# Dense packing of the 496 field pairs into 248 units per pass, with mixed factor tiles and step-level scheduling

A Trainium2 kernel in raw Bass, reviewed for correctness before it was run.

## The reference

~~~python
import numpy as np
import jax
import jax.numpy as jnp
def _softmax(x, axis=-1):
    return jax.nn.softmax(x, axis=axis)
def _gelu(x):
    return jax.nn.gelu(x, approximate=True)
def _silu(x):
    return jax.nn.silu(x)
def _sigmoid(x):
    return jax.nn.sigmoid(x)
def _layernorm(x, axis=-1, eps=1e-05):
    m = jnp.mean(x, axis=axis, keepdims=True)
    v = jnp.var(x, axis=axis, keepdims=True)
    return (x - m) / jnp.sqrt(v + eps)
def _scatter_add(tgt, idx, src, axis=0):
    return tgt.at[idx].add(src)
def _segment_sum(src, seg, n):
    return jax.ops.segment_sum(src, seg, n)
kernel_name = 'mk_dlrm_tower_d1_rec_r8_578936'
def setup_inputs(seed: int=0):
    np.random.seed(seed)
    _w = jnp.asarray
    def _rec_inputs():
        import jax
        import jax.numpy as jnp
        _tk = jax.random.key(seed)
        dense_ctx = jax.random.normal(jax.random.fold_in(_tk, 190), (1024, 16), jnp.float32)
        ids = jnp.stack([jax.random.randint(jax.random.fold_in(_tk, 200 + f), (1024,), 0, v, jnp.int32) for f, v in enumerate([1250, 125000, 12500, 12500, 1250, 1000, 1000, 125000, 1000, 125000, 12500, 1250, 1250, 1250, 1000, 12500, 1000, 1250, 1250, 1250, 1000, 1250, 1000, 1000, 12500, 1000, 1250, 12500, 1000, 1250, 1000, 1000])], axis=1)
        tbl_0 = 0.05 * jax.random.normal(jax.random.fold_in(_tk, 500 + 0), (1250, 64), jnp.float32)
        tbl_1 = 0.05 * jax.random.normal(jax.random.fold_in(_tk, 500 + 1), (125000, 64), jnp.float32)
        tbl_2 = 0.05 * jax.random.normal(jax.random.fold_in(_tk, 500 + 2), (12500, 64), jnp.float32)
        tbl_3 = 0.05 * jax.random.normal(jax.random.fold_in(_tk, 500 + 3), (12500, 64), jnp.float32)
        tbl_4 = 0.05 * jax.random.normal(jax.random.fold_in(_tk, 500 + 4), (1250, 64), jnp.float32)
        tbl_5 = 0.05 * jax.random.normal(jax.random.fold_in(_tk, 500 + 5), (1000, 64), jnp.float32)
        tbl_6 = 0.05 * jax.random.normal(jax.random.fold_in(_tk, 500 + 6), (1000, 64), jnp.float32)
        tbl_7 = 0.05 * jax.random.normal(jax.random.fold_in(_tk, 500 + 7), (125000, 64), jnp.float32)
        tbl_8 = 0.05 * jax.random.normal(jax.random.fold_in(_tk, 500 + 8), (1000, 64), jnp.float32)
        tbl_9 = 0.05 * jax.random.normal(jax.random.fold_in(_tk, 500 + 9), (125000, 64), jnp.float32)
        tbl_10 = 0.05 * jax.random.normal(jax.random.fold_in(_tk, 500 + 10), (12500, 64), jnp.float32)
        tbl_11 = 0.05 * jax.random.normal(jax.random.fold_in(_tk, 500 + 11), (1250, 64), jnp.float32)
        tbl_12 = 0.05 * jax.random.normal(jax.random.fold_in(_tk, 500 + 12), (1250, 64), jnp.float32)
        tbl_13 = 0.05 * jax.random.normal(jax.random.fold_in(_tk, 500 + 13), (1250, 64), jnp.float32)
        tbl_14 = 0.05 * jax.random.normal(jax.random.fold_in(_tk, 500 + 14), (1000, 64), jnp.float32)
        tbl_15 = 0.05 * jax.random.normal(jax.random.fold_in(_tk, 500 + 15), (12500, 64), jnp.float32)
        tbl_16 = 0.05 * jax.random.normal(jax.random.fold_in(_tk, 500 + 16), (1000, 64), jnp.float32)
        tbl_17 = 0.05 * jax.random.normal(jax.random.fold_in(_tk, 500 + 17), (1250, 64), jnp.float32)
        tbl_18 = 0.05 * jax.random.normal(jax.random.fold_in(_tk, 500 + 18), (1250, 64), jnp.float32)
        tbl_19 = 0.05 * jax.random.normal(jax.random.fold_in(_tk, 500 + 19), (1250, 64), jnp.float32)
        tbl_20 = 0.05 * jax.random.normal(jax.random.fold_in(_tk, 500 + 20), (1000, 64), jnp.float32)
        tbl_21 = 0.05 * jax.random.normal(jax.random.fold_in(_tk, 500 + 21), (1250, 64), jnp.float32)
        tbl_22 = 0.05 * jax.random.normal(jax.random.fold_in(_tk, 500 + 22), (1000, 64), jnp.float32)
        tbl_23 = 0.05 * jax.random.normal(jax.random.fold_in(_tk, 500 + 23), (1000, 64), jnp.float32)
        tbl_24 = 0.05 * jax.random.normal(jax.random.fold_in(_tk, 500 + 24), (12500, 64), jnp.float32)
        tbl_25 = 0.05 * jax.random.normal(jax.random.fold_in(_tk, 500 + 25), (1000, 64), jnp.float32)
        tbl_26 = 0.05 * jax.random.normal(jax.random.fold_in(_tk, 500 + 26), (1250, 64), jnp.float32)
        tbl_27 = 0.05 * jax.random.normal(jax.random.fold_in(_tk, 500 + 27), (12500, 64), jnp.float32)
        tbl_28 = 0.05 * jax.random.normal(jax.random.fold_in(_tk, 500 + 28), (1000, 64), jnp.float32)
        tbl_29 = 0.05 * jax.random.normal(jax.random.fold_in(_tk, 500 + 29), (1250, 64), jnp.float32)
        tbl_30 = 0.05 * jax.random.normal(jax.random.fold_in(_tk, 500 + 30), (1000, 64), jnp.float32)
        tbl_31 = 0.05 * jax.random.normal(jax.random.fold_in(_tk, 500 + 31), (1000, 64), jnp.float32)
        _rk = jax.random.fold_in(_tk, 7)
        W_top1 = 0.0606339 * jax.random.normal(jax.random.fold_in(_tk, 801), (272, 512), jnp.float32)
        W_top2 = 0.0441942 * jax.random.normal(jax.random.fold_in(_tk, 802), (512, 256), jnp.float32)
        W_top3 = 0.0625 * jax.random.normal(jax.random.fold_in(_tk, 803), (256, 1), jnp.float32)
        b_top1 = jnp.zeros((512,), jnp.float32)
        b_top2 = jnp.zeros((256,), jnp.float32)
        return (dense_ctx, ids, tbl_0, tbl_1, tbl_2, tbl_3, tbl_4, tbl_5, tbl_6, tbl_7, tbl_8, tbl_9, tbl_10, tbl_11, tbl_12, tbl_13, tbl_14, tbl_15, tbl_16, tbl_17, tbl_18, tbl_19, tbl_20, tbl_21, tbl_22, tbl_23, tbl_24, tbl_25, tbl_26, tbl_27, tbl_28, tbl_29, tbl_30, tbl_31, W_top1, b_top1, W_top2, b_top2, W_top3)
    dense_ctx, ids, tbl_0, tbl_1, tbl_2, tbl_3, tbl_4, tbl_5, tbl_6, tbl_7, tbl_8, tbl_9, tbl_10, tbl_11, tbl_12, tbl_13, tbl_14, tbl_15, tbl_16, tbl_17, tbl_18, tbl_19, tbl_20, tbl_21, tbl_22, tbl_23, tbl_24, tbl_25, tbl_26, tbl_27, tbl_28, tbl_29, tbl_30, tbl_31, W_top1, b_top1, W_top2, b_top2, W_top3 = _rec_inputs()
    def _L0_rec_setup():
        import jax, jax.numpy as jnp
        import numpy as np
        EMB_DIM = 64
        NUM_FIELDS = 32
        NUM_PAIRS = NUM_FIELDS * (NUM_FIELDS - 1) // 2
        D1 = 256
        BATCH = 256
        key = jax.random.key(seed)
        k1, k2, k3 = jax.random.split(key, 3)
        feat_emb = jax.random.normal(k1, (BATCH, NUM_FIELDS, EMB_DIM), dtype=jnp.float32)
        lim_k = float(np.sqrt(6.0 / (EMB_DIM + EMB_DIM)))
        kernel = jax.random.uniform(k2, (EMB_DIM, NUM_PAIRS, EMB_DIM), minval=-lim_k, maxval=lim_k, dtype=jnp.float32)
        lim_w = float(np.sqrt(6.0 / (NUM_PAIRS + D1)))
        W = jax.random.uniform(k3, (D1, NUM_PAIRS), minval=-lim_w, maxval=lim_w, dtype=jnp.float32)
        b = jnp.zeros((D1,), dtype=jnp.float32)
        return {'feat_emb': feat_emb, 'kernel': kernel, 'W': W, 'b': b}
    _L0_rec_all = _L0_rec_setup()
    _L0_rec_in = {k: v for k, v in _L0_rec_all.items() if k in ('kernel', 'W', 'b')}
    del _L0_rec_all
    return {'dense_ctx': dense_ctx, 'ids': ids, 'tbl_0': tbl_0, 'tbl_1': tbl_1, 'tbl_2': tbl_2, 'tbl_3': tbl_3, 'tbl_4': tbl_4, 'tbl_5': tbl_5, 'tbl_6': tbl_6, 'tbl_7': tbl_7, 'tbl_8': tbl_8, 'tbl_9': tbl_9, 'tbl_10': tbl_10, 'tbl_11': tbl_11, 'tbl_12': tbl_12, 'tbl_13': tbl_13, 'tbl_14': tbl_14, 'tbl_15': tbl_15, 'tbl_16': tbl_16, 'tbl_17': tbl_17, 'tbl_18': tbl_18, 'tbl_19': tbl_19, 'tbl_20': tbl_20, 'tbl_21': tbl_21, 'tbl_22': tbl_22, 'tbl_23': tbl_23, 'tbl_24': tbl_24, 'tbl_25': tbl_25, 'tbl_26': tbl_26, 'tbl_27': tbl_27, 'tbl_28': tbl_28, 'tbl_29': tbl_29, 'tbl_30': tbl_30, 'tbl_31': tbl_31, 'W_top1': W_top1, 'b_top1': b_top1, 'W_top2': W_top2, 'b_top2': b_top2, 'W_top3': W_top3, 'L0_rec_kernel': _L0_rec_in['kernel'], 'L0_rec_W': _L0_rec_in['W'], 'L0_rec_b': _L0_rec_in['b']}
def reference(dense_ctx, ids, tbl_0, tbl_1, tbl_2, tbl_3, tbl_4, tbl_5, tbl_6, tbl_7, tbl_8, tbl_9, tbl_10, tbl_11, tbl_12, tbl_13, tbl_14, tbl_15, tbl_16, tbl_17, tbl_18, tbl_19, tbl_20, tbl_21, tbl_22, tbl_23, tbl_24, tbl_25, tbl_26, tbl_27, tbl_28, tbl_29, tbl_30, tbl_31, W_top1, b_top1, W_top2, b_top2, W_top3, L0_rec_kernel, L0_rec_W, L0_rec_b):
    import jax
    import jax.numpy as jnp
    def _L0_rec_ref(feat_emb, kernel, W, b):
        import jax, jax.numpy as jnp
        import numpy as np
        EMB_DIM = 64
        NUM_FIELDS = 32
        NUM_PAIRS = NUM_FIELDS * (NUM_FIELDS - 1) // 2
        D1 = 256
        BATCH = 256
        num_fields = feat_emb.shape[1]
        rows, cols = np.triu_indices(num_fields, k=1)
        p = feat_emb[:, rows, :]
        q = feat_emb[:, cols, :]
        pij = jnp.einsum('bpe,dpe,bpd->bp', p, kernel, q)
        return pij @ W.T + b
    e = jnp.stack([tbl_0[ids[:, 0]], tbl_1[ids[:, 1]], tbl_2[ids[:, 2]], tbl_3[ids[:, 3]], tbl_4[ids[:, 4]], tbl_5[ids[:, 5]], tbl_6[ids[:, 6]], tbl_7[ids[:, 7]], tbl_8[ids[:, 8]], tbl_9[ids[:, 9]], tbl_10[ids[:, 10]], tbl_11[ids[:, 11]], tbl_12[ids[:, 12]], tbl_13[ids[:, 13]], tbl_14[ids[:, 14]], tbl_15[ids[:, 15]], tbl_16[ids[:, 16]], tbl_17[ids[:, 17]], tbl_18[ids[:, 18]], tbl_19[ids[:, 19]], tbl_20[ids[:, 20]], tbl_21[ids[:, 21]], tbl_22[ids[:, 22]], tbl_23[ids[:, 23]], tbl_24[ids[:, 24]], tbl_25[ids[:, 25]], tbl_26[ids[:, 26]], tbl_27[ids[:, 27]], tbl_28[ids[:, 28]], tbl_29[ids[:, 29]], tbl_30[ids[:, 30]], tbl_31[ids[:, 31]]], axis=1)
    z = _L0_rec_ref(e, L0_rec_kernel, L0_rec_W, L0_rec_b)
    z = z.reshape(z.shape[0], -1)
    h = jnp.concatenate([z, dense_ctx], axis=1)
    h = jnp.maximum(h @ W_top1 + b_top1, 0.0)
    h = jnp.maximum(h @ W_top2 + b_top2, 0.0)
    y = h @ W_top3
    return y
_drawn_inputs = setup_inputs
def setup_inputs(seed=0):
    import zlib
    import numpy as np
    out = dict(_drawn_inputs(seed))
    spreads = {'b_top1': (0.0, 0.1), 'b_top2': (0.0, 0.1), 'L0_rec_b': (0.0, 0.1)}
    factors = {'tbl_0': 3.415,
     'tbl_1': 3.217,
     'tbl_2': 3.405,
     'tbl_3': 3.231,
     'tbl_4': 3.594,
     'tbl_5': 3.265,
     'tbl_6': 3.116,
     'tbl_7': 3.077,
     'tbl_8': 3.344,
     'tbl_9': 2.946,
     'tbl_10': 3.409,
     'tbl_11': 3.097,
     'tbl_12': 3.148,
     'tbl_13': 3.492,
     'tbl_14': 3.197,
     'tbl_15': 3.256,
     'tbl_16': 3.382,
     'tbl_17': 3.08,
     'tbl_18': 3.412,
     'tbl_19': 2.936,
     'tbl_20': 3.023,
     'tbl_21': 3.476,
     'tbl_22': 3.531,
     'tbl_23': 3.113,
     'tbl_24': 3.219,
     'tbl_25': 3.124,
     'tbl_26': 3.24,
     'tbl_27': 3.385,
     'tbl_28': 3.569,
     'tbl_29': 3.36,
     'tbl_30': 3.25,
     'tbl_31': 3.29}
    for name, (base, spread) in spreads.items():
        noise = np.random.default_rng([zlib.crc32(name.encode()), seed]).standard_normal(out[name].shape)
        drawn = base * np.exp(spread * noise) if base else spread * noise
        out[name] = jnp.asarray(drawn.astype(out[name].dtype))
    for name, factor in factors.items():
        out[name] = (out[name] * factor).astype(out[name].dtype)
    return out
~~~

## The kernel before

This version passed the check below.

~~~python
import numpy as np
import concourse.bass as bass
from concourse import mybir
from contextlib import ExitStack
F32 = mybir.dt.float32
F32R = mybir.dt.float32r
I32 = mybir.dt.int32
ALU = mybir.AluOpType
ACT = mybir.ActivationFunctionType
FIELDS, DIM, BATCH, DENSE = 32, 64, 1024, 16
P = 128
ROWS = 512
PASSES = BATCH // ROWS
BT = ROWS // P
BLOCKS = FIELDS // 2
NBLOCKS = PASSES * BLOCKS
UNITS = BLOCKS * BLOCKS
STEPS = UNITS // 2
NSTEPS = PASSES * STEPS
QUADS = STEPS // 2
NQUADS = PASSES * QUADS
CHUNK = 16
CHUNKS = UNITS // CHUNK
QUAD_UNITS = 4
KSLOTS = 8
BUFS = 3
AHEAD = 2
K_AHEAD = 3
XSLOTS = 6
EARLY = 10
Q_UNITS = 64
QUARTERS = UNITS // Q_UNITS
Q_QUADS = Q_UNITS // QUAD_UNITS
C_OUT, H1, H2 = 256, 512, 256
PAIR_ROWS = QUARTERS * P
def pass_units():
    units = []
    for n in range(BLOCKS):
        if n % 2:
            units += [(2 * n - 1, n - 1), (2 * n + 1, n)]
        for m in range(n):
            units += [(2 * n + 1, m), (2 * n, m)]
    return units
PASS_UNITS = pass_units()
def unit_pairs(unit):
    j, m = unit
    return [(i, j) if i < j else None for i in (2 * m, 2 * m + 1)]
def pij_row(w, half):
    q, v = w // Q_UNITS, w % Q_UNITS
    return P * q + 32 * (v % 4) + 2 * (v // 4) + half
FREE_ROWS = [divmod(pij_row(2 * s, 1), P) for s in range(STEPS) if unit_pairs(PASS_UNITS[2 * s])[1] is None]
assert 2 * len(FREE_ROWS) == DENSE
def quad_block(k):
    units = PASS_UNITS[QUAD_UNITS * (k % QUADS):QUAD_UNITS * (k % QUADS + 1)]
    return k // QUADS * BLOCKS + max(j // 2 for j, _ in units)
def block_places():
    first, last = {}, {}
    for k in range(NQUADS):
        for j, _ in PASS_UNITS[QUAD_UNITS * (k % QUADS):QUAD_UNITS * (k % QUADS + 1)]:
            b = k // QUADS * BLOCKS + j // 2
            first.setdefault(b, k)
            last[b] = k
    places = {1: 0}
    for b in range(AHEAD, NBLOCKS):
        places[b] = places[b - 1] + 3
        if b < BLOCKS:
            places[b] = min(places[b], max(b - 1, first[b] - 1))
        if b >= XSLOTS:
            places[b] = max(places[b], last[b - XSLOTS] + 1)
        if (places[b] + 2) % Q_QUADS <= 2:
            end = places[b] + 2 - (places[b] + 2) % Q_QUADS
            places[b] = end + 1 if end + 1 <= first[b] - 3 else end - 3
        assert places[b] <= first[b]
    return {b: places[b] for b in range(AHEAD, NBLOCKS)}
BLOCK_PLACES = block_places()
assert len(set(BLOCK_PLACES.values())) == len(BLOCK_PLACES)
BLOCK_AT = {k: b for b, k in BLOCK_PLACES.items()}
STARTUP = [("k", 0), ("k", 1), ("x", 0), ("k", 2), ("x", 1)]
CHUNK_AT = {max(CHUNK // QUAD_UNITS * (c - K_AHEAD) - 3, 0): c for c in range(K_AHEAD, CHUNKS)}
def build(nc, dense_t, ids, tables, w_pair, b_pair, w1, b1, w2, b2, w3, kraw, ident_in, sel_in, out):
    k_scratch = nc.dram_tensor("k_split", (CHUNKS, 2, 2, DIM, 1024), F32, kind="Internal").ap()
    ctx = ExitStack()
    with ctx:
        def sb(name, shape, dt=F32):
            return ctx.enter_context(nc.sbuf_tensor(name, shape, dt))
        def sem(name):
            return ctx.enter_context(nc.semaphore(name))
        xt = sb("xt", [P, NBLOCKS * ROWS])
        xr = sb("xr", [P, XSLOTS, 2, 2, ROWS], F32R)
        gathered = [sb(f"gathered{i}", [P, BT, P]) for i in range(2)]
        xsplit = [sb(f"xsplit{i}", [P, 2, ROWS], F32R) for i in range(2)]
        kslot = [sb(f"kslot{i}", [P, QUAD_UNITS, P], F32R) for i in range(KSLOTS)]
        ksplit = [sb(f"ksplit{i}", [P, 2, 1024]) for i in range(2)]
        prod = sb("prod", [P, 4, 2, ROWS])
        pij_sb = [sb(f"pij{p}", [P, QUARTERS, ROWS]) for p in range(PASSES)]
        w_eff = sb("w_eff", [P, QUARTERS, H1])
        b_eff = sb("b_eff", [P, H1 // P])
        b1_sb = sb("b1_sb", [P, H1 // P])
        bp_sb = sb("bp_sb", [P, C_OUT // P])
        ident = sb("ident", [P, P])
        sel = sb("sel", [P, 62])
        idx = sb("idx", [P, BATCH // P, FIELDS], I32)
        def part_of(start, rows, cols):
            return xt[0:rows, start:start + cols], start + cols
        second = BLOCKS * ROWS
        wp_sb, at = part_of(second, P, 2 * PAIR_ROWS)
        w1_sb, at = part_of(at, P, 2 * H1)
        wp_sb = wp_sb.rearrange("p (c n) -> p c n", c=2)
        w1_sb = w1_sb.rearrange("p (c n) -> p c n", c=2)
        assert at <= second + 4 * ROWS
        w2_sb, at = part_of(0, P, 4 * H2)
        w2_sb = w2_sb.rearrange("p (c n) -> p c n", c=4)
        w3_sb, at = part_of(at, P, 2)
        b2_sb, at = part_of(at, P, 2)
        TOWER_LOADS = 3
        h1_sb = [xt[:, second + 4 * p * ROWS:second + 4 * (p + 1) * ROWS].rearrange("p (c n) -> p c n", c=4)
                 for p in range(PASSES)]
        h2_sb = [xt[:, second + (8 + 2 * p) * ROWS:second + (10 + 2 * p) * ROWS].rearrange("p (c n) -> p c n", c=2)
                 for p in range(PASSES)]
        y_sb = ksplit[0][0:1, 0, 0:BATCH]
        t_ps = ctx.enter_context(nc.psum_tensor("t_ps", [P, BUFS, 2, ROWS], F32))
        acc = ctx.enter_context(nc.psum_tensor("acc", [P, ROWS], F32))
        tp = ctx.enter_context(nc.psum_tensor("tp", [P, ROWS], F32))
        banks = [t_ps[:, i // 2, i % 2, :] for i in range(2 * BUFS)]
        consts_in = sem("consts_in")
        idx_in = sem("idx_in")
        w_in = sem("w_in")
        block_in = [sem(f"block_in{i}") for i in range(2)]
        transposed = sem("transposed")
        x_hi_done = sem("x_hi_done")
        x_lo_done = sem("x_lo_done")
        x_odd_ready = sem("x_odd_ready")
        x_even_early = sem("x_even_early")
        x_even_ready = sem("x_even_ready")
        kraw_in = [sem(f"kraw_in{i}") for i in range(2)]
        k_hi_done = sem("k_hi_done")
        k_lo_done = sem("k_lo_done")
        k_stored = [sem(f"k_stored{i}") for i in range(2)]
        kslot_in = [sem(f"kslot_in{i}") for i in range(KSLOTS)]
        t_ready = sem("t_ready")
        prod_ready = sem("prod_ready")
        summed = sem("summed")
        pij_ready = sem("pij_ready")
        w_eff_mm = sem("w_eff_mm")
        w_eff_done = sem("w_eff_done")
        w_eff_in = sem("w_eff_in")
        dense_in = [sem(f"dense_in{p}") for p in range(PASSES)]
        tower_in = sem("tower_in")
        mm_done = sem("mm_done")
        act_done = sem("act_done")
        out_done = sem("out_done")
        block = ctx.enter_context(nc.Block())
        @block.sync
        def _(sp):
            def load_raw(c):
                sp.dma_start(ksplit[c % 2][:, 1, :], kraw[c, :, :]).then_inc(kraw_in[c % 2], 16)
            def store_split(c):
                sp.wait_ge(k_lo_done, c + 1)
                for a in range(2):
                    sp.dma_start(k_scratch[c, a, :, :, :].rearrange("s d x -> d s x"),
                                 ksplit[c % 2][64 * a:64 * a + 64, :, :]).then_inc(k_stored[c % 2], 16)
            def load_next_raw(c):
                sp.wait_ge(k_stored[c % 2], 32 * (c // 2 + 1))
                if c + 2 < CHUNKS:
                    load_raw(c + 2)
            def load_slot(k):
                c, v = k % QUADS * QUAD_UNITS // CHUNK, k * QUAD_UNITS % CHUNK
                src = k_scratch[c, v // 8, :, :, P * (v % 8):P * (v % 8 + QUAD_UNITS)]
                sp.dma_start(kslot[k % KSLOTS][:].rearrange("p u n -> p (u n)").bitcast(F32),
                             src.rearrange("s d x -> (s d) x")).then_inc(kslot_in[k % KSLOTS], 16)
            def load_dense(p):
                sp.wait_ge(pij_ready, QUARTERS * (p + 1))
                for i, (q, r) in enumerate(FREE_ROWS):
                    sp.dma_start(pij_sb[p][r:r + 33:32, q, :],
                                 dense_t[2 * i:2 * i + 2, p * ROWS:(p + 1) * ROWS]).then_inc(dense_in[p], 16)
            sp.dma_start(idx[:], ids.rearrange("(t p) f -> p t f", p=P)).then_inc(idx_in, 16)
            load_raw(0)
            load_raw(1)
            sp.dma_start(ident[:], ident_in).then_inc(consts_in, 16)
            sp.dma_start(sel[:], sel_in).then_inc(consts_in, 16)
            for dst, src in ((wp_sb, w_pair.rearrange("(c p) n -> p c n", p=P)),
                             (w1_sb, w1[0:C_OUT, :].rearrange("(c p) n -> p c n", p=P)),
                             (bp_sb[:], b_pair), (b1_sb[:], b1)):
                sp.dma_start(dst, src).then_inc(w_in, 16)
            for c in range(K_AHEAD):
                store_split(c)
                load_next_raw(c)
                if c < 2:
                    for k in range(CHUNK // QUAD_UNITS * c, CHUNK // QUAD_UNITS * (c + 1)):
                        load_slot(k)
            for k in range(NQUADS):
                if k - 3 in CHUNK_AT:
                    store_split(CHUNK_AT[k - 3])
                if k - 4 in CHUNK_AT:
                    load_next_raw(CHUNK_AT[k - 4])
                if k + KSLOTS < NQUADS:
                    sp.wait_ge(t_ready, 2 * k + 2)
                    load_slot(k + KSLOTS)
                if k == 2 * Q_QUADS:
                    sp.wait_ge(w_eff_done, 1)
                    for i, (q, r) in enumerate(FREE_ROWS):
                        sp.dma_start(w_eff[r:r + 33:32, q, :],
                                     w1[C_OUT + 2 * i:C_OUT + 2 * i + 2, :]).then_inc(w_eff_in, 16)
                if k == QUADS + 6:
                    load_dense(0)
                if k == QUADS + 4:
                    sp.wait_ge(prod_ready, STEPS)
                    for dst, src in ((w2_sb, w2.rearrange("(c p) n -> p c n", p=P)), (w3_sb, w3), (b2_sb, b2)):
                        sp.dma_start(dst, src).then_inc(tower_in, 16)
            load_dense(PASSES - 1)
            sp.wait_ge(act_done, PASSES * (4 + 2 + 1))
            sp.dma_start(out, y_sb).then_inc(out_done, 16)
            sp.wait_ge(out_done, 16)
        @block.gpsimd
        def _(pool):
            pool.wait_ge(idx_in, 16)
            for b in range(NBLOCKS):
                p, n = b // BLOCKS, b % BLOCKS
                if b >= 2:
                    pool.wait_ge(transposed, b - 1)
                for t in range(BT):
                    for half in range(2):
                        f = 2 * n + half
                        pool.indirect_dma_start(
                            out=gathered[b % 2][:, t, DIM * half:DIM * (half + 1)], out_offset=None,
                            in_=tables[f],
                            in_offset=bass.IndirectOffsetOnAxis(ap=idx[:, p * BT + t, f:f + 1], axis=0),
                        ).then_inc(block_in[b % 2], 16)
        @block.tensor
        def _(pe):
            def transpose_block(b):
                pe.wait_ge(block_in[b % 2], P * (b // 2 + 1))
                if b:
                    pe.wait_ge(x_hi_done, b)
                for t in range(BT):
                    mm = pe.transpose(tp[:, t * P:(t + 1) * P], gathered[b % 2][:, t, :], ident[:])
                mm.then_inc(transposed, 1)
            def fold_weights(quarters):
                for m in quarters:
                    for c in range(2):
                        pe.matmul(banks[m], wp_sb[:, c, P * m:P * (m + 1)], w1_sb[:, c, :],
                                  start=(c == 0), stop=(c == 1))
            def fold_bias():
                for m in range(H1 // P):
                    for c in range(2):
                        mm = pe.matmul(banks[4][:, m:m + 1], w1_sb[:, c, P * m:P * (m + 1)], bp_sb[:, c:c + 1],
                                       start=(c == 0), stop=(c == 1))
                mm.then_inc(w_eff_mm, 1)
            seen = {}
            def products(k):
                pe.wait_ge(kslot_in[k % KSLOTS], 16 * (k // KSLOTS + 1))
                for s in (2 * k, 2 * k + 1):
                    if s % 2 or s < 2 * BUFS:
                        if s >= BUFS:
                            pe.wait_ge(prod_ready, s - BUFS + 1)
                    for h in range(2):
                        w = 2 * s + h
                        j, m = PASS_UNITS[w % UNITS]
                        b = w // UNITS * BLOCKS + j // 2
                        if b > seen.get(j % 2, -1):
                            seen[j % 2] = b
                            if j % 2:
                                pe.wait_ge(x_odd_ready, b + 1)
                            elif b < EARLY:
                                pe.wait_ge(x_even_early, b + 1)
                            else:
                                pe.wait_ge(x_even_ready, b - EARLY + 1)
                        for part in range(2):
                            mm = pe.matmul(t_ps[:, s % BUFS, h, :], kslot[k % KSLOTS][:, w % QUAD_UNITS, :],
                                           xr[:, b % XSLOTS, j % 2, part, :], start=(part == 0), stop=(part == 1))
                    mm.then_inc(t_ready, 1)
            def sum_over_e(k):
                c = k % (Q_UNITS // QUAD_UNITS)
                if k and c == 0:
                    pe.wait_ge(pij_ready, k * QUAD_UNITS // Q_UNITS)
                pe.wait_ge(prod_ready, 2 * k + 2)
                for g in range(QUAD_UNITS):
                    mm = pe.matmul(acc[32 * g:32 * g + 32, :], sel[:, 30 - 2 * c:62 - 2 * c],
                                   prod[:, 2 * (k % 2) + g // 2, g % 2, :],
                                   start=(c == 0), stop=(c == Q_UNITS // QUAD_UNITS - 1))
                mm.then_inc(summed, 1)
            pe.wait_ge(consts_in, 32)
            pe.wait_ge(w_in, 64)
            fold_weights(range(0, 3))
            transpose_block(0)
            fold_weights(range(3, QUARTERS))
            fold_bias()
            transpose_block(1)
            pe.wait_ge(w_eff_done, 1)
            for k in range(NQUADS):
                if k in BLOCK_AT:
                    transpose_block(BLOCK_AT[k])
                products(k)
                if k:
                    sum_over_e(k - 1)
            sum_over_e(NQUADS - 1)
            count = [0]
            def layer_bank(terms):
                n = count[0]
                count[0] += 1
                if n >= len(banks):
                    pe.wait_ge(act_done, n - len(banks) + 1)
                for k, (w, x) in enumerate(terms):
                    mm = pe.matmul(banks[n % len(banks)], w, x, start=(k == 0), stop=(k == len(terms) - 1))
                mm.then_inc(mm_done, 1)
            pe.wait_ge(tower_in, 16 * TOWER_LOADS)
            pe.wait_ge(w_eff_in, 16 * len(FREE_ROWS))
            for p in range(PASSES):
                pe.wait_ge(pij_ready, QUARTERS * (p + 1))
                pe.wait_ge(dense_in[p], 16 * len(FREE_ROWS))
                for m in range(4):
                    layer_bank([(w_eff[:, c, P * m:P * (m + 1)], pij_sb[p][:, c, :]) for c in range(QUARTERS)])
            for p in range(PASSES):
                pe.wait_ge(act_done, 4 * p + 4)
                for m in range(2):
                    layer_bank([(w2_sb[:, c, P * m:P * (m + 1)], h1_sb[p][:, c, :]) for c in range(4)])
            pe.wait_ge(act_done, PASSES * (4 + 2))
            for c in range(2):
                for p in range(PASSES):
                    mm = pe.matmul(banks[p][32 * p:32 * p + 1, :], w3_sb[:, c:c + 1], h2_sb[p][:, c, :],
                                   start=(c == 0), stop=(c == 1))
            mm.then_inc(mm_done, 1)
        @block.vector
        def _(dve):
            def split_k(c):
                dve.wait_ge(k_hi_done, c + 1)
                nc.vector.tensor_tensor(ksplit[c % 2][:, 1, :].bitcast(F32R), ksplit[c % 2][:, 1, :],
                                        ksplit[c % 2][:, 0, :], ALU.subtract).then_inc(k_lo_done, 1)
            def split_x(b):
                dve.wait_ge(x_hi_done, b + 1)
                nc.vector.tensor_tensor(xsplit[b % 2][:, 1, :], xt[:, b * ROWS:(b + 1) * ROWS],
                                        xsplit[b % 2][:, 0, :].bitcast(F32), ALU.subtract).then_inc(x_lo_done, 1)
                if b < EARLY:
                    dve.wait_ge(x_lo_done, b + 1)
                    for half in range(2):
                        last = nc.vector.tensor_copy(xr[64 * half:64 * half + 64, b % XSLOTS, 0, :, :],
                                                     xsplit[b % 2][0:64, :, :].bitcast(F32))
                    last.then_inc(x_even_early, 1)
            def multiply(s):
                first, m0 = s // STEPS * BLOCKS, PASS_UNITS[2 * s % UNITS][1]
                m1 = PASS_UNITS[2 * s % UNITS + 1][1]
                start = (first + m0) * ROWS
                if m0 == m1:
                    x = xt[:, start:start + ROWS].unsqueeze(1).to_broadcast([P, 2, ROWS])
                else:
                    x = xt[:, start:start + 2 * ROWS].rearrange("p (h n) -> p h n", h=2)
                dve.wait_ge(t_ready, s + 1)
                if s % 2 == 0 and s >= 4:
                    dve.wait_ge(summed, s // 2 - 1)
                nc.vector.tensor_tensor(prod[:, s % 4, :, :], t_ps[:, s % BUFS, :, :], x, ALU.mult)\
                  .then_inc(prod_ready, 1)
            for kind, n in STARTUP:
                split_x(n) if kind == "x" else split_k(n)
            for k in range(NQUADS):
                b = BLOCK_AT.get(k)
                if b is not None and b < EARLY:
                    split_x(b)
                multiply(2 * k)
                multiply(2 * k + 1)
                if b is not None and b >= EARLY:
                    split_x(b)
                if k - 2 in CHUNK_AT:
                    split_k(CHUNK_AT[k - 2])
        @block.scalar
        def _(act):
            def copy(dst, src):
                return nc.scalar.activation(dst, src, ACT.Copy)
            def round_k(c):
                act.wait_ge(kraw_in[c % 2], 16 * (c // 2 + 1))
                copy(ksplit[c % 2][:, 0, :].bitcast(F32R), ksplit[c % 2][:, 1, :]).then_inc(k_hi_done, 1)
            def prepare_x(b):
                act.wait_ge(transposed, b + 1)
                if b == BLOCKS:
                    act.wait_ge(w_eff_mm, 1)
                if b - 2 in range(EARLY):
                    act.wait_ge(x_even_early, b - 1)
                copy(xsplit[b % 2][:, 0, :], tp[:])
                copy(xt[:, b * ROWS:(b + 1) * ROWS], tp[:]).then_inc(x_hi_done, 1)
                act.wait_ge(x_lo_done, b + 1)
                for f in (1, 0) if b >= EARLY else (1,):
                    for half in range(2):
                        last = copy(xr[64 * half:64 * half + 64, b % XSLOTS, f, :, :],
                                    xsplit[b % 2][64 * f:64 * f + 64, :, :].bitcast(F32))
                    last.then_inc(x_odd_ready if f else x_even_ready, 1)
            for kind, n in STARTUP:
                prepare_x(n) if kind == "x" else round_k(n)
                if (kind, n) == ("x", 0):
                    act.wait_ge(w_eff_mm, 1)
                    for m in range(QUARTERS):
                        copy(w_eff[:, m, :], banks[m])
                    for m in range(H1 // P):
                        last = nc.scalar.activation(b_eff[:, m:m + 1], banks[4][:, m:m + 1], ACT.Identity,
                                                    bias=b1_sb[:, m:m + 1])
                    last.then_inc(w_eff_done, 1)
            for k in range(NQUADS):
                if k in BLOCK_AT:
                    prepare_x(BLOCK_AT[k])
                if k in CHUNK_AT:
                    round_k(CHUNK_AT[k])
                if QUAD_UNITS * (k + 1) % Q_UNITS == 0:
                    q = QUAD_UNITS * k // Q_UNITS
                    act.wait_ge(summed, k + 1)
                    copy(pij_sb[q // QUARTERS][:, q % QUARTERS, :], acc[:]).then_inc(pij_ready, 1)
            count = [0]
            def finish(dst, bias):
                n = count[0]
                count[0] += 1
                act.wait_ge(mm_done, n + 1)
                nc.scalar.activation(dst, banks[n % len(banks)], ACT.Relu, bias=bias).then_inc(act_done, 1)
            act.wait_ge(w_eff_done, 1)
            act.wait_ge(tower_in, 16 * TOWER_LOADS)
            for p in range(PASSES):
                for m in range(4):
                    finish(h1_sb[p][:, m, :], b_eff[:, m:m + 1])
            for p in range(PASSES):
                for m in range(2):
                    finish(h2_sb[p][:, m, :], b2_sb[:, m:m + 1])
            act.wait_ge(mm_done, PASSES * (4 + 2) + 1)
            for p in range(PASSES):
                copy(y_sb[:, p * ROWS:(p + 1) * ROWS], banks[p][32 * p:32 * p + 1, :]).then_inc(act_done, 1)
def lay_out(inputs):
    a = {k: np.asarray(v) for k, v in inputs.items()}
    rows, cols = np.triu_indices(FIELDS, k=1)
    number = {(int(i), int(j)): p for p, (i, j) in enumerate(zip(rows, cols))}
    k_in, w_in = a["L0_rec_kernel"], a["L0_rec_W"]
    kraw = np.zeros((CHUNKS, 2, DIM, CHUNK // 2, 2, DIM), k_in.dtype)
    w_pair = np.zeros((C_OUT, PAIR_ROWS), w_in.dtype)
    for w, unit in enumerate(PASS_UNITS):
        c, v = w // CHUNK, w % CHUNK
        for half, pair in enumerate(unit_pairs(unit)):
            if pair is not None:
                kraw[c, v // 8, :, v % 8, half, :] = k_in[:, number[pair], :]
                w_pair[:, pij_row(w, half)] = w_in[:, number[pair]]
    sel = np.zeros((P, 62), np.float32)
    sel[0:64, 30] = 1.0
    sel[64:128, 31] = 1.0
    def columns(x):
        return np.ascontiguousarray(x.reshape(-1, P).T)
    return {
        "dense_t": np.ascontiguousarray(a["dense_ctx"].T), "ids": a["ids"],
        **{f"tbl_{f}": a[f"tbl_{f}"] for f in range(FIELDS)},
        "w_pair": w_pair, "b_pair": columns(a["L0_rec_b"]),
        "w1": a["W_top1"], "b1": columns(a["b_top1"]), "w2": a["W_top2"], "b2": columns(a["b_top2"]),
        "w3": columns(a["W_top3"]), "kraw": kraw.reshape(CHUNKS, P, 1024),
        "ident": np.eye(P, dtype=np.float32), "sel": sel,
    }
def kernel(**inputs):
    import concourse.bacc as bacc
    from concourse.bass_utils import run_bass_kernel_spmd
    arrays = {f"{k}_dram": np.ascontiguousarray(v) for k, v in lay_out(inputs).items()}
    nc = bacc.Bacc("TRN2", target_bir_lowering=False, num_devices=1)
    d = {k[:-5]: nc.dram_tensor(k, v.shape, mybir.dt.from_np(v.dtype), kind="ExternalInput").ap()
         for k, v in arrays.items()}
    out = nc.dram_tensor("y_dram", (1, BATCH), F32, kind="ExternalOutput").ap()
    build(nc, d["dense_t"], d["ids"], [d[f"tbl_{f}"] for f in range(FIELDS)], d["w_pair"], d["b_pair"], d["w1"],
          d["b1"], d["w2"], d["b2"], d["w3"], d["kraw"], d["ident"], d["sel"], out)
    r = run_bass_kernel_spmd(nc, [arrays], core_ids=[0])
    return np.asarray(r.results[0]["y_dram"]).reshape(BATCH, 1)
~~~

## The change

The old schedule ran 256 two-pair units per batch pass, and 16 of those had an empty half. The new one packs all 496 pairs into 248 full units. Two units per group of four fields take their factors from a small `mixed` tile, with the kernel matrix transposed on the host where the contracted field is the lower one. Block transposes, splits and mixing are now placed per step rather than per quad. The last quarter of each pass closes after 14 quads, and the 16 dense-context features use the free rows that remain.

~~~diff
--- before.py
+++ after.py
@@ -13,69 +13,86 @@
 PASSES = BATCH // ROWS
 BT = ROWS // P
 BLOCKS = FIELDS // 2
 NBLOCKS = PASSES * BLOCKS
-UNITS = BLOCKS * BLOCKS
+UNITS = FIELDS * (FIELDS - 1) // 4
 STEPS = UNITS // 2
 NSTEPS = PASSES * STEPS
 QUADS = STEPS // 2
 NQUADS = PASSES * QUADS
 CHUNK = 16
-CHUNKS = UNITS // CHUNK
+CHUNKS = -(-UNITS // CHUNK)
 QUAD_UNITS = 4
 KSLOTS = 8
 BUFS = 3
 AHEAD = 2
 K_AHEAD = 3
 XSLOTS = 6
 EARLY = 10
 Q_UNITS = 64
-QUARTERS = UNITS // Q_UNITS
+QUARTERS = -(-UNITS // Q_UNITS)
 Q_QUADS = Q_UNITS // QUAD_UNITS
 C_OUT, H1, H2 = 256, 512, 256
 PAIR_ROWS = QUARTERS * P
 def pass_units():
-    units = []
-    for n in range(BLOCKS):
-        if n % 2:
-            units += [(2 * n - 1, n - 1), (2 * n + 1, n)]
+    def unit(m, j):
+        return (m, j, (2 * m, 2 * m + 1))
+    units, left = [], None
+    for n in range(0, BLOCKS, 2):
+        if left:
+            units += [left, unit(n - 1, 2 * n + 1)]
+            left = unit(n - 1, 2 * n)
+        for m in range(n - 1 if left else n):
+            units += [unit(m, 2 * n + 1), unit(m, 2 * n)]
         for m in range(n):
-            units += [(2 * n + 1, m), (2 * n, m)]
+            units += [unit(m, 2 * n + 3), unit(m, 2 * n + 2)]
+        if left:
+            units += [left, unit(n, 2 * n + 2)]
+            left = None
+        else:
+            left = unit(n, 2 * n + 2)
+        units += [(None, 2 * n + 1, (2 * n, 2 * n + 3)), (None, 2 * n + 3, (2 * n, 2 * n + 2))]
     return units
 PASS_UNITS = pass_units()
-def unit_pairs(unit):
-    j, m = unit
-    return [(i, j) if i < j else None for i in (2 * m, 2 * m + 1)]
+assert len(PASS_UNITS) == UNITS
 def pij_row(w, half):
     q, v = w // Q_UNITS, w % Q_UNITS
     return P * q + 32 * (v % 4) + 2 * (v // 4) + half
-FREE_ROWS = [divmod(pij_row(2 * s, 1), P) for s in range(STEPS) if unit_pairs(PASS_UNITS[2 * s])[1] is None]
-assert 2 * len(FREE_ROWS) == DENSE
-def quad_block(k):
-    units = PASS_UNITS[QUAD_UNITS * (k % QUADS):QUAD_UNITS * (k % QUADS + 1)]
-    return k // QUADS * BLOCKS + max(j // 2 for j, _ in units)
+FREE_ROW, FREE_ROWS = 2 * (UNITS % Q_UNITS // 4), DENSE // 4
+assert FREE_ROW + FREE_ROWS == 32
+def step_units(s):
+    w = 2 * (s % STEPS)
+    return PASS_UNITS[w:w + 2], s // STEPS * BLOCKS
+MIXED_STEP = [s for s in range(NSTEPS) if step_units(s)[0][0][0] is None]
+def closes_quarter(k):
+    return k % QUADS % Q_QUADS == Q_QUADS - 1 or k % QUADS == QUADS - 1
 def block_places():
     first, last = {}, {}
-    for k in range(NQUADS):
-        for j, _ in PASS_UNITS[QUAD_UNITS * (k % QUADS):QUAD_UNITS * (k % QUADS + 1)]:
-            b = k // QUADS * BLOCKS + j // 2
-            first.setdefault(b, k)
-            last[b] = k
-    places = {1: 0}
+    for s in range(NSTEPS):
+        units, start = step_units(s)
+        for _, j, factors in units:
+            for f in (j,) + factors:
+                first.setdefault(start + f // 2, s)
+            last[start + j // 2] = s
+    places = {AHEAD - 1: -1}
     for b in range(AHEAD, NBLOCKS):
-        places[b] = places[b - 1] + 3
+        places[b] = places[b - 1] + 6
         if b < BLOCKS:
-            places[b] = min(places[b], max(b - 1, first[b] - 1))
-        if b >= XSLOTS:
-            places[b] = max(places[b], last[b - XSLOTS] + 1)
-        if (places[b] + 2) % Q_QUADS <= 2:
-            end = places[b] + 2 - (places[b] + 2) % Q_QUADS
-            places[b] = end + 1 if end + 1 <= first[b] - 3 else end - 3
-        assert places[b] <= first[b]
-    return {b: places[b] for b in range(AHEAD, NBLOCKS)}
+            places[b] = min(places[b], max(places[b - 1] + 2, first[b] - 2))
+        earliest = max(places[b - 1], last.get(b - XSLOTS, -1)) + 1
+        places[b] = max(places[b], earliest)
+        for k in range(1, NQUADS):
+            if closes_quarter(k) and 2 * k - 2 <= places[b] < 2 * k + 4:
+                if 2 * k + 4 <= first[b] - 6:
+                    places[b] = 2 * k + 4
+                elif 2 * k - 3 >= earliest:
+                    places[b] = 2 * k - 3
+        assert places[b - 1] < places[b] <= first[b], (b, places, first, last)
+    return places
 BLOCK_PLACES = block_places()
-assert len(set(BLOCK_PLACES.values())) == len(BLOCK_PLACES)
-BLOCK_AT = {k: b for b, k in BLOCK_PLACES.items()}
+BLOCK_AT = {s: b for b, s in BLOCK_PLACES.items()}
+MIXED_AT = {max(s - 4, BLOCK_PLACES.get(2 * t + 1, -1)): t for t, s in enumerate(MIXED_STEP)}
+assert len(MIXED_AT) == NBLOCKS // 2
 STARTUP = [("k", 0), ("k", 1), ("x", 0), ("k", 2), ("x", 1)]
 CHUNK_AT = {max(CHUNK // QUAD_UNITS * (c - K_AHEAD) - 3, 0): c for c in range(K_AHEAD, CHUNKS)}
 def build(nc, dense_t, ids, tables, w_pair, b_pair, w1, b1, w2, b2, w3, kraw, ident_in, sel_in, out):
     k_scratch = nc.dram_tensor("k_split", (CHUNKS, 2, 2, DIM, 1024), F32, kind="Internal").ap()
@@ -98,8 +115,9 @@
         b1_sb = sb("b1_sb", [P, H1 // P])
         bp_sb = sb("bp_sb", [P, C_OUT // P])
         ident = sb("ident", [P, P])
         sel = sb("sel", [P, 62])
+        mixed = sb("mixed", [P, 2, ROWS])
         idx = sb("idx", [P, BATCH // P, FIELDS], I32)
         def part_of(start, rows, cols):
             return xt[0:rows, start:start + cols], start + cols
         second = BLOCKS * ROWS
@@ -131,8 +149,9 @@
         x_lo_done = sem("x_lo_done")
         x_odd_ready = sem("x_odd_ready")
         x_even_early = sem("x_even_early")
         x_even_ready = sem("x_even_ready")
+        mixed_ready = sem("mixed_ready")
         kraw_in = [sem(f"kraw_in{i}") for i in range(2)]
         k_hi_done = sem("k_hi_done")
         k_lo_done = sem("k_lo_done")
         k_stored = [sem(f"k_stored{i}") for i in range(2)]
@@ -167,13 +186,15 @@
                 c, v = k % QUADS * QUAD_UNITS // CHUNK, k * QUAD_UNITS % CHUNK
                 src = k_scratch[c, v // 8, :, :, P * (v % 8):P * (v % 8 + QUAD_UNITS)]
                 sp.dma_start(kslot[k % KSLOTS][:].rearrange("p u n -> p (u n)").bitcast(F32),
                              src.rearrange("s d x -> (s d) x")).then_inc(kslot_in[k % KSLOTS], 16)
+            def free_rows(x, g):
+                return x[32 * g + FREE_ROW:32 * g + 32, QUARTERS - 1, :]
             def load_dense(p):
                 sp.wait_ge(pij_ready, QUARTERS * (p + 1))
-                for i, (q, r) in enumerate(FREE_ROWS):
-                    sp.dma_start(pij_sb[p][r:r + 33:32, q, :],
-                                 dense_t[2 * i:2 * i + 2, p * ROWS:(p + 1) * ROWS]).then_inc(dense_in[p], 16)
+                for g in range(4):
+                    sp.dma_start(free_rows(pij_sb[p], g), dense_t[FREE_ROWS * g:FREE_ROWS * (g + 1),
+                                                                  p * ROWS:(p + 1) * ROWS]).then_inc(dense_in[p], 16)
             sp.dma_start(idx[:], ids.rearrange("(t p) f -> p t f", p=P)).then_inc(idx_in, 16)
             load_raw(0)
             load_raw(1)
             sp.dma_start(ident[:], ident_in).then_inc(consts_in, 16)
@@ -197,11 +218,11 @@
                     sp.wait_ge(t_ready, 2 * k + 2)
                     load_slot(k + KSLOTS)
                 if k == 2 * Q_QUADS:
                     sp.wait_ge(w_eff_done, 1)
-                    for i, (q, r) in enumerate(FREE_ROWS):
-                        sp.dma_start(w_eff[r:r + 33:32, q, :],
-                                     w1[C_OUT + 2 * i:C_OUT + 2 * i + 2, :]).then_inc(w_eff_in, 16)
+                    for g in range(4):
+                        row = C_OUT + FREE_ROWS * g
+                        sp.dma_start(free_rows(w_eff, g), w1[row:row + FREE_ROWS, :]).then_inc(w_eff_in, 16)
                 if k == QUADS + 6:
                     load_dense(0)
                 if k == QUADS + 4:
                     sp.wait_ge(prod_ready, STEPS)
@@ -246,39 +267,41 @@
                         mm = pe.matmul(banks[4][:, m:m + 1], w1_sb[:, c, P * m:P * (m + 1)], bp_sb[:, c:c + 1],
                                        start=(c == 0), stop=(c == 1))
                 mm.then_inc(w_eff_mm, 1)
             seen = {}
-            def products(k):
-                pe.wait_ge(kslot_in[k % KSLOTS], 16 * (k // KSLOTS + 1))
-                for s in (2 * k, 2 * k + 1):
-                    if s % 2 or s < 2 * BUFS:
-                        if s >= BUFS:
-                            pe.wait_ge(prod_ready, s - BUFS + 1)
-                    for h in range(2):
-                        w = 2 * s + h
-                        j, m = PASS_UNITS[w % UNITS]
-                        b = w // UNITS * BLOCKS + j // 2
-                        if b > seen.get(j % 2, -1):
-                            seen[j % 2] = b
-                            if j % 2:
-                                pe.wait_ge(x_odd_ready, b + 1)
-                            elif b < EARLY:
-                                pe.wait_ge(x_even_early, b + 1)
-                            else:
-                                pe.wait_ge(x_even_ready, b - EARLY + 1)
-                        for part in range(2):
-                            mm = pe.matmul(t_ps[:, s % BUFS, h, :], kslot[k % KSLOTS][:, w % QUAD_UNITS, :],
-                                           xr[:, b % XSLOTS, j % 2, part, :], start=(part == 0), stop=(part == 1))
-                    mm.then_inc(t_ready, 1)
+            def wait_for_x(b, odd):
+                if b <= seen.get(odd, -1):
+                    return
+                seen[odd] = b
+                if odd:
+                    pe.wait_ge(x_odd_ready, b + 1)
+                elif b < EARLY:
+                    pe.wait_ge(x_even_early, b + 1)
+                else:
+                    pe.wait_ge(x_even_ready, b - EARLY + 1)
+            def products(s):
+                k = s // 2
+                if s % 2 == 0:
+                    pe.wait_ge(kslot_in[k % KSLOTS], 16 * (k // KSLOTS + 1))
+                if s >= BUFS and (s % 2 or s < 2 * BUFS):
+                    pe.wait_ge(prod_ready, s - BUFS + 1)
+                units, start = step_units(s)
+                for h, (_, j, _) in enumerate(units):
+                    wait_for_x(start + j // 2, j % 2)
+                    for part in range(2):
+                        mm = pe.matmul(t_ps[:, s % BUFS, h, :], kslot[k % KSLOTS][:, 2 * (s % 2) + h, :],
+                                       xr[:, (start + j // 2) % XSLOTS, j % 2, part, :],
+                                       start=(part == 0), stop=(part == 1))
+                mm.then_inc(t_ready, 1)
             def sum_over_e(k):
-                c = k % (Q_UNITS // QUAD_UNITS)
+                q, c = k % QUADS // Q_QUADS, k % QUADS % Q_QUADS
                 if k and c == 0:
-                    pe.wait_ge(pij_ready, k * QUAD_UNITS // Q_UNITS)
+                    pe.wait_ge(pij_ready, k // QUADS * QUARTERS + q)
                 pe.wait_ge(prod_ready, 2 * k + 2)
                 for g in range(QUAD_UNITS):
                     mm = pe.matmul(acc[32 * g:32 * g + 32, :], sel[:, 30 - 2 * c:62 - 2 * c],
                                    prod[:, 2 * (k % 2) + g // 2, g % 2, :],
-                                   start=(c == 0), stop=(c == Q_UNITS // QUAD_UNITS - 1))
+                                   start=(c == 0), stop=closes_quarter(k))
                 mm.then_inc(summed, 1)
             pe.wait_ge(consts_in, 32)
             pe.wait_ge(w_in, 64)
             fold_weights(range(0, 3))
@@ -287,11 +310,12 @@
             fold_bias()
             transpose_block(1)
             pe.wait_ge(w_eff_done, 1)
             for k in range(NQUADS):
-                if k in BLOCK_AT:
-                    transpose_block(BLOCK_AT[k])
-                products(k)
+                for s in (2 * k, 2 * k + 1):
+                    if s in BLOCK_AT:
+                        transpose_block(BLOCK_AT[s])
+                    products(s)
                 if k:
                     sum_over_e(k - 1)
             sum_over_e(NQUADS - 1)
             count = [0]
@@ -303,12 +327,12 @@
                 for k, (w, x) in enumerate(terms):
                     mm = pe.matmul(banks[n % len(banks)], w, x, start=(k == 0), stop=(k == len(terms) - 1))
                 mm.then_inc(mm_done, 1)
             pe.wait_ge(tower_in, 16 * TOWER_LOADS)
-            pe.wait_ge(w_eff_in, 16 * len(FREE_ROWS))
+            pe.wait_ge(w_eff_in, 16 * 4)
             for p in range(PASSES):
                 pe.wait_ge(pij_ready, QUARTERS * (p + 1))
-                pe.wait_ge(dense_in[p], 16 * len(FREE_ROWS))
+                pe.wait_ge(dense_in[p], 16 * 4)
                 for m in range(4):
                     layer_bank([(w_eff[:, c, P * m:P * (m + 1)], pij_sb[p][:, c, :]) for c in range(QUARTERS)])
             for p in range(PASSES):
                 pe.wait_ge(act_done, 4 * p + 4)
@@ -336,30 +360,32 @@
                         last = nc.vector.tensor_copy(xr[64 * half:64 * half + 64, b % XSLOTS, 0, :, :],
                                                      xsplit[b % 2][0:64, :, :].bitcast(F32))
                     last.then_inc(x_even_early, 1)
             def multiply(s):
-                first, m0 = s // STEPS * BLOCKS, PASS_UNITS[2 * s % UNITS][1]
-                m1 = PASS_UNITS[2 * s % UNITS + 1][1]
-                start = (first + m0) * ROWS
-                if m0 == m1:
+                ((m0, _, _), (m1, _, _)), first = step_units(s)
+                if m0 is None:
+                    dve.wait_ge(mixed_ready, MIXED_STEP.index(s) + 1)
+                    x = mixed[:]
+                elif m0 == m1:
+                    start = (first + m0) * ROWS
                     x = xt[:, start:start + ROWS].unsqueeze(1).to_broadcast([P, 2, ROWS])
                 else:
-                    x = xt[:, start:start + 2 * ROWS].rearrange("p (h n) -> p h n", h=2)
+                    x = xt[:, (first + m0) * ROWS:(first + 2 * m1 - m0) * ROWS]
+                    x = x.rearrange("p (h n) -> p h n", h=2)[:, :, 0:ROWS]
                 dve.wait_ge(t_ready, s + 1)
                 if s % 2 == 0 and s >= 4:
                     dve.wait_ge(summed, s // 2 - 1)
                 nc.vector.tensor_tensor(prod[:, s % 4, :, :], t_ps[:, s % BUFS, :, :], x, ALU.mult)\
                   .then_inc(prod_ready, 1)
             for kind, n in STARTUP:
                 split_x(n) if kind == "x" else split_k(n)
             for k in range(NQUADS):
-                b = BLOCK_AT.get(k)
-                if b is not None and b < EARLY:
-                    split_x(b)
-                multiply(2 * k)
-                multiply(2 * k + 1)
-                if b is not None and b >= EARLY:
-                    split_x(b)
+                for s in (2 * k, 2 * k + 1):
+                    if BLOCK_AT.get(s, NBLOCKS) < EARLY:
+                        split_x(BLOCK_AT[s])
+                    multiply(s)
+                    if BLOCK_AT.get(s - 1, -1) >= EARLY:
+                        split_x(BLOCK_AT[s - 1])
                 if k - 2 in CHUNK_AT:
                     split_k(CHUNK_AT[k - 2])
         @block.scalar
         def _(act):
@@ -381,8 +407,15 @@
                     for half in range(2):
                         last = copy(xr[64 * half:64 * half + 64, b % XSLOTS, f, :, :],
                                     xsplit[b % 2][64 * f:64 * f + 64, :, :].bitcast(F32))
                     last.then_inc(x_odd_ready if f else x_even_ready, 1)
+            def mix(t):
+                if t:
+                    act.wait_ge(prod_ready, MIXED_STEP[t - 1] + 1)
+                first, second = (xt[:, b * ROWS:(b + 1) * ROWS] for b in (2 * t, 2 * t + 1))
+                copy(mixed[0:DIM, :, :], first[0:DIM, :].unsqueeze(1).to_broadcast([DIM, 2, ROWS]))
+                copy(mixed[DIM:P, 0, :], second[DIM:P, :])
+                copy(mixed[DIM:P, 1, :], second[0:DIM, :]).then_inc(mixed_ready, 1)
             for kind, n in STARTUP:
                 prepare_x(n) if kind == "x" else round_k(n)
                 if (kind, n) == ("x", 0):
                     act.wait_ge(w_eff_mm, 1)
@@ -391,17 +424,20 @@
                     for m in range(H1 // P):
                         last = nc.scalar.activation(b_eff[:, m:m + 1], banks[4][:, m:m + 1], ACT.Identity,
                                                     bias=b1_sb[:, m:m + 1])
                     last.then_inc(w_eff_done, 1)
+            mix(0)
             for k in range(NQUADS):
-                if k in BLOCK_AT:
-                    prepare_x(BLOCK_AT[k])
+                for s in (2 * k, 2 * k + 1):
+                    if s in BLOCK_AT:
+                        prepare_x(BLOCK_AT[s])
+                    if s in MIXED_AT:
+                        mix(MIXED_AT[s])
                 if k in CHUNK_AT:
                     round_k(CHUNK_AT[k])
-                if QUAD_UNITS * (k + 1) % Q_UNITS == 0:
-                    q = QUAD_UNITS * k // Q_UNITS
+                if closes_quarter(k):
                     act.wait_ge(summed, k + 1)
-                    copy(pij_sb[q // QUARTERS][:, q % QUARTERS, :], acc[:]).then_inc(pij_ready, 1)
+                    copy(pij_sb[k // QUADS][:, k % QUADS // Q_QUADS, :], acc[:]).then_inc(pij_ready, 1)
             count = [0]
             def finish(dst, bias):
                 n = count[0]
                 count[0] += 1
@@ -424,14 +460,15 @@
     number = {(int(i), int(j)): p for p, (i, j) in enumerate(zip(rows, cols))}
     k_in, w_in = a["L0_rec_kernel"], a["L0_rec_W"]
     kraw = np.zeros((CHUNKS, 2, DIM, CHUNK // 2, 2, DIM), k_in.dtype)
     w_pair = np.zeros((C_OUT, PAIR_ROWS), w_in.dtype)
-    for w, unit in enumerate(PASS_UNITS):
+    for w, (_, j, factors) in enumerate(PASS_UNITS):
         c, v = w // CHUNK, w % CHUNK
-        for half, pair in enumerate(unit_pairs(unit)):
-            if pair is not None:
-                kraw[c, v // 8, :, v % 8, half, :] = k_in[:, number[pair], :]
-                w_pair[:, pij_row(w, half)] = w_in[:, number[pair]]
+        for half, i in enumerate(factors):
+            n = number[min(i, j), max(i, j)]
+            k_pair = k_in[:, n, :]
+            kraw[c, v // 8, :, v % 8, half, :] = k_pair if i < j else k_pair.T
+            w_pair[:, pij_row(w, half)] = w_in[:, n]
     sel = np.zeros((P, 62), np.float32)
     sel[0:64, 30] = 1.0
     sel[64:128, 31] = 1.0
     def columns(x):
~~~

## The check

The check is the build for the chip, then a run in the instruction-level simulator with its race detector on. The run must end, and the outputs must be finite and agree with the reference within bounds. The ways it can end:

A. it passes
B. a data race: two accesses to the same memory (SBUF, PSUM or DRAM) that nothing orders, a PSUM bank conflict among them
C. a semaphore race: a wait that different increments can meet, or an increment or clear that is not ordered with a wait and can change what the wait sees
D. deadlock or hang: instructions wait on each other for ever, whether the build finds the cycle, the simulator stops, or the run times out
E. NaN or inf turns up in an output or on the way
F. wrong values: finite, but they differ from the reference by more than the check allows
G. a read of memory that was never written or still holds another tile's data, or an access out of bounds
H. the build refuses the kernel: no space, an operand or instruction that the hardware rules do not allow, or a check of the builder such as low-precision accumulation
I. the chip stops the program with an error

## The review, before the run

**Pair coverage and packing, safe.** For n=0 and n=2 the units cover every pair among fields 0–7 once, and the pattern repeats with period 4. Every step has equal m, m1 = m0+1, or is mixed. `first + 2 * m1 - m0` therefore spans exactly two blocks. `k_pair if i < j else k_pair.T` is right: when j is the lower field, the contraction runs over e.

**Derived constants.** UNITS=248, STEPS=124, QUADS=62, NQUADS=124, CHUNKS=16, QUARTERS=4. QUADS is no longer a multiple of 4 (quads per chunk), so every modulus of a global quad index needs checking.

**Kernel slot loads, least trusted.** `load_slot` still has `c, v = k % QUADS * QUAD_UNITS // CHUNK, k * QUAD_UNITS % CHUNK`.
- The chunk uses the pass-local quad, but the offset uses the global one.
- With QUADS=64 these agreed, because 256 % 16 = 0. Now 62·4 = 248 and 248 % 16 = 8.
- At k=62, c=0 but v=8, so units 8–11 are loaded where units 0–3 are wanted. At k=64, v=0 where 8 is wanted.
- Every second-pass quad loads from the other half of its chunk. At k=122 and 123 it reads the zero half of chunk 15.
- PE multiplies these by the x of `step_units(s)`, which is pass-local and correct. Kernel matrix and fields therefore disagree for batch rows 512–1023.
- All those bytes were stored and waited on in the first pass, so nothing hangs, races or goes NaN.
- pij has a spread of about 0.2 and feeds z at about 0.23. Its share of the first layer is comparable to the dense features, so the error is not at rounding level.

**`mixed`, safe.** ACT writes it after `act.wait_ge(prod_ready, MIXED_STEP[t - 1] + 1)`, and DVE reads it after `mixed_ready`. The contents match the factors (2n, 2n+3) and (2n, 2n+2). Its xt inputs are ordered by the `x_lo_done` wait in `prepare_x`.

**Back-to-back mixed steps 123 and 124, safe.** `mix(8)` sits at ACT step 120 and waits for prod_ready 124. Steps 120–123 need nothing later from ACT, since `mix(7)` is at 119.

**Block places, safe.** By hand: 2→1, 3→3, 4→5, 5→9, 8→26, 9→27, 10→34, 15→66, 18→98, 20→124, 21→130. Each is at most `first[b]` and beyond `last[b-6]`. `transposed` therefore orders the `xr` slot reuse. Late blocks are first used more than one step after their place, so the late `split_x` suffices.

**Quarter closing, safe.** Closings at local quads 15, 31, 47 and 61 give four `pij_ready` per pass, matching `k // QUADS * QUARTERS + q`. Block 20 falls at step 124, inside the closing window. PE needs only x_hi_done 20 and blocks 16–18, so `sum_over_e(61)` still runs.

**PSUM, safe.** `t_ps` plus `acc` and `tp` use eight banks. Even steps without their own wait are covered by the previous `sum_over_e`, which waits for prod_ready s−2. `acc` restarts per quadrant only after `pij_ready`. The Trainium skill's PSUM page makes `first_mm` clear per bank and quadrant, which suits this layout.

**Free rows, safe.** Rows 28–31 of each quadrant in quarter 3 receive zeros from `sel`. Four DMAs then overwrite them, matching `16 * 4` on both waits.

**Overlays in xt, safe.** Tower weights wait for prod_ready 124, and `mixed_ready` ties the ACT reads to that. `prepare_x(16)` still waits on `w_eff_mm`.

**Space, safe.** About 206,600 bytes per partition, against the roughly 208 KiB that the skill's SBUF page gives as usable.

**Chances.** A 3, B 2, C 1, D 2, E 0.5, F 90, G 0.5, H 1, I 0.

Forecast: F.

## The result

The version gave wrong values.

~~~text
output 0 (1024, 1): relative error 5.296e-01 (under 2e-2 is asked for); farthest at (542, 0): 0.29765021800994873 for -0.08932793885469437
~~~

## The repair

A later version passed the same check. Against the failing version:

~~~diff
--- before.py
+++ after.py
@@ -43,14 +43,14 @@
             left = unit(n - 1, 2 * n)
         for m in range(n - 1 if left else n):
             units += [unit(m, 2 * n + 1), unit(m, 2 * n)]
-        for m in range(n):
-            units += [unit(m, 2 * n + 3), unit(m, 2 * n + 2)]
         if left:
             units += [left, unit(n, 2 * n + 2)]
             left = None
         else:
             left = unit(n, 2 * n + 2)
-        units += [(None, 2 * n + 1, (2 * n, 2 * n + 3)), (None, 2 * n + 3, (2 * n, 2 * n + 2))]
+        second = [unit(m, j) for m in range(n) for j in (2 * n + 3, 2 * n + 2)]
+        units += second[:8] + [(None, 2 * n + 1, (2 * n, 2 * n + 3)), (None, 2 * n + 3, (2 * n, 2 * n + 2))]
+        units += second[8:]
     return units
 PASS_UNITS = pass_units()
 assert len(PASS_UNITS) == UNITS
@@ -82,7 +82,7 @@
         places[b] = max(places[b], earliest)
         for k in range(1, NQUADS):
             if closes_quarter(k) and 2 * k - 2 <= places[b] < 2 * k + 4:
-                if 2 * k + 4 <= first[b] - 6:
+                if 2 * k + 4 <= first[b] - 4:
                     places[b] = 2 * k + 4
                 elif 2 * k - 3 >= earliest:
                     places[b] = 2 * k - 3
@@ -183,7 +183,7 @@
                 if c + 2 < CHUNKS:
                     load_raw(c + 2)
             def load_slot(k):
-                c, v = k % QUADS * QUAD_UNITS // CHUNK, k * QUAD_UNITS % CHUNK
+                c, v = divmod(k % QUADS * QUAD_UNITS, CHUNK)
                 src = k_scratch[c, v // 8, :, :, P * (v % 8):P * (v % 8 + QUAD_UNITS)]
                 sp.dma_start(kslot[k % KSLOTS][:].rearrange("p u n -> p (u n)").bitcast(F32),
                              src.rearrange("s d x -> (s d) x")).then_inc(kslot_in[k % KSLOTS], 16)
~~~

## Which parts matter

Each of these was run through the same check:

- only the part of the repair at lines 46 to 47 (from `for m in range(n):`) of the failing version: was refused by the build ("AssertionError:  /   line 54, in <module>: assert len(PASS_UNITS) == UNITS")
- only the part of the repair at lines 53 to 53 (from `units += [(None, 2 * n + 1, (2 * n, 2 * n + 3)), (None, 2 * n + 3, (2 `) of the failing version: was refused by the build ("AssertionError:  /   line 58, in <module>: assert len(PASS_UNITS) == UNITS")
- only the part of the repair at lines 85 to 85 (from `if 2 * k + 4 <= first[b] - 6:`) of the failing version: gave wrong values, as before
- only the part of the repair at lines 186 to 186 (from `c, v = k % QUADS * QUAD_UNITS // CHUNK, k * QUAD_UNITS % CHUNK`) of the failing version: passed the check

## Why

The fault is one line in the `sync` engine's `load_slot`, and the diff does not touch it:

`c, v = k % QUADS * QUAD_UNITS // CHUNK, k * QUAD_UNITS % CHUNK`

The chunk `c` comes from the pass-local quad `k % QUADS`. The offset `v` inside the chunk comes from the global quad `k`. After the first pass the two agree only if one pass is a whole number of chunks. Before the change a pass had 256 units, and 256 % 16 = 0. Now `UNITS = FIELDS * (FIELDS - 1) // 4` is 248, `QUADS` is 62, and 248 % 16 = 8.

In the first pass, k from 0 to 61, both expressions are the same, so the slots are right. In the second pass let l = k − 62. The right offset is 4l % 16, and the code computes (4l + 248) % 16 = (4l + 8) % 16. Every quad of that pass therefore loads from the other half of its chunk:
- k = 62: c = 0 and v = 8, so units 8–11 arrive where 0–3 are wanted.
- k = 64: c = 0 and v = 0, where 8 is wanted.
- k = 122 and 123: c = 15 and v = 8 and 12. Chunk 15 holds only units 240–247, so both load the half that `kraw = np.zeros(...)` left zero.

The tensor engine pairs the slot with `units, start = step_units(s)`, which is pass-local and right. Each product of the second pass thus joins the correct fields with another unit's kernel matrices (with zeros in the last two quads), and the result lands in the `pij_sb[1]` row of the unit that was meant.

Nothing else objects. `load_next_raw(15)` runs at trip k = 49 and waits for the last store, while `load_slot(62)` is issued at trip k = 54, so every byte read has been written and ordered. Shapes and semaphore counts do not depend on `v`. The outcome is finite and wrong. The worst row in the message, 542, lies in the second pass (rows 512–1023), as this account requires.

The repair's line 186, `c, v = divmod(k % QUADS * QUAD_UNITS, CHUNK)`, takes both numbers from one pass-local unit index. Run alone, it passed the check, so it is sufficient. It is also a true cure, because the slot now holds the matrices that `products` expects.

The other parts are not needed for this fault:
- Line 85 changes the margin at which a block's place moves past the end of a quarter. Alone it gave wrong values, as before.
- Lines 46–47 and line 53 move the mixed units earlier within a group and belong together. One alone drops the second group of units, the other alone emits it twice, and either way `assert len(PASS_UNITS) == UNITS` refuses the build. The two together without line 186 were not run. They reorder units but leave 248 per pass, so the wrong offset would remain.

The evidence does not settle how the 5.296e-01 is spread. The message names only the farthest row, not whether rows 0–511 agree, and it does not define the relative error.

## On a chip

Yes: the loads read valid, finished bytes at the wrong address, so a chip would silently compute batch rows 512–1023 with the wrong kernel matrices. This rests on the address arithmetic in the code; no run on a chip is shown.

## The review in hindsight

The review was right in cause and letter. What decided it was the line "QUADS is no longer a multiple of 4 (quads per chunk), so every modulus of a global quad index needs checking." That turned a changed constant into a search. The search reached `load_slot`, whose faulty line stands in the diff only as unchanged context.

It then worked the offset out for k = 62, 64, 122 and 123. It also noted that the bytes were stored in the first pass, which ruled out a race, a hang and NaN and left wrong values.

Its judgement that the error would exceed the bound rested on rough spreads that were not derived there. The measured 5.296e-01 bears the conclusion out. The places it called safe (`mixed`, block places, quarter closing, free rows, overlays) stand unchanged in the run with line 186 alone, which passed.

## What to carry to other kernels

When a change alters a count per pass, list every index formed with `%` or `//` from a global counter, unchanged lines included, and test whether the new count is still a multiple of each divisor. Where a quotient and a remainder describe one address, take both from the same reduced index, as `divmod` does. Evaluate the formula at the first trip of the second pass: the first pass agrees by construction, and neither semaphores nor a race detector see a valid read of the wrong data.
